# A change to a kernel

A Trainium2 kernel in raw Bass. Each change is traced through the code before it is run; then its result is given, and at the end why.

## The kernel

This version passes the check below. Parts that the changes do not touch are left out, as marked.

~~~python
from contextlib import ExitStack
import concourse.bass as bass
from concourse import mybir
F32 = mybir.dt.float32
F32R = mybir.dt.float32r
BF16 = mybir.dt.bfloat16
I32 = mybir.dt.int32
ALU = mybir.AluOpType
ACT = mybir.ActivationFunctionType
AX = mybir.AxisListType
P = 128
BANK = 512
PADS = P
LN_EPS = 1e-5
LOWEST = -3.0e38
def wait(eng, sem, n):
    if not isinstance(n, int) or n > 0:
        eng.wait_ge(sem, n)
def xattn_moe(nc, x, ctx, Wq, Wk, Wv, Wo, bo, gate_w, gate_b, w1, b1, w3, b3, w2, b2,
              sw1, sb1, sw3, sb3, sw2, sb2, out):
    B, N, D = x.shape
    _, NK, DC = ctx.shape
    INNER = Wq.shape[1]
    DH = 64
    HEADS = INNER // DH
    E, _, H = w1.shape
    TOP = 2
    T = B * N
    NT = T // P
    TPB = N // P
    KD = D // P
    HK = HEADS * NK
    NJ = INNER // P
    BK = B * NK
    KC = [(0, P), (P, DC - P)]
    SCALE = DH ** -0.5
# ... lines 37 to 53 stand in the diff
    def tiles_of(rows):
        return rows[0:T, :].rearrange("(b p j) d -> p b j d", p=P, j=TPB)
    x_tiles = tiles_of(x.rearrange("b n d -> (b n) d"))
    out_tiles = tiles_of(out)
    xn2_dram = nc.dram_tensor("xn2_scratch", [T + PADS, D], F32, kind="Internal").ap()
    acc_dram = [nc.dram_tensor(f"acc{i}_scratch", [T + PADS, D], F32, kind="Internal").ap() for i in range(2)]
    slots_dram = nc.dram_tensor("slots_scratch", [BLOCKS * P, 2], I32, kind="Internal").ap()
    xn2_tiles = tiles_of(xn2_dram)
    acc_tiles = [tiles_of(a) for a in acc_dram]
    stack = ExitStack()
    with stack:
        def sb(name, shape, dt, on=stack):
            return on.enter_context(nc.sbuf_tensor(name, shape, dt))
        def sem(name):
            return stack.enter_context(nc.semaphore(name))
# ... lines 69 to 79 left out
        pre = ExitStack()
# ... lines 81 to 89 left out
        yrow = sb("yrow", [P, YRING, D], F32)
        ws13h = sb("ws13h", [P, KD, 2 * H], F32R)
        ws2h = sb("ws2h", [P, KH, D], F32R)
        raw = ExitStack()
# ... lines 94 to 96 left out
        ws13l = sb("ws13l", [P, KD, 2 * H], F32R)
        ws2l = sb("ws2l", [P, KH, D], F32R)
        bs13 = sb("bs13", [P, 2 * H], F32)
        init = ExitStack()
# ... lines 101 to 111 stand in the diff
        wkl = sb("wkl", [P, 2, INNER], F32R, pre)
# ... lines 113 to 124 stand in the diff
        xTl = sb("xTl", [P, 2, D], F32R, att)
        st1 = sb("st1", [P, 2, 6], F32, att)
        mv1 = sb("mv1", [P, 2, 2], F32, att)
        rs1 = sb("rs1", [P, 2, 2], F32, att)
        nm1 = sb("nm1", [P, 2, 1], F32, att)
        pre = ExitStack()
        raw = ExitStack()
# ... lines 132 to 156 left out
        marked = sb("marked", [P, TOP, 8, E], F32, att)
        mark = sb("mark", [P, TOP, 8, E], F32, att)
        score = sb("score", [P, 8, E], F32, att)
        biased = sb("biased", [P, 8, E], F32, att)
        chosen = sb("chosen", [P, 8 + 1, E], BF16, att)
# ... lines 162 to 167 stand in the diff
        math = ExitStack()
        sb("below_math", [P, (E - 2) * KD * 2 * H], F32, math)
        rest_marked = sb("rest_marked", [P, TOP, NREST, E], F32, math)
        rest_mark = sb("rest_mark", [P, TOP, NREST, E], F32, math)
# ... lines 172 to 177 left out
        passed8 = sb("passed8", [P, NU, E], F32, math)
        begin8 = sb("begin8", [P, NU, E], F32, math)
        units = sb("units", [P, 4, NU], F32, math)
        sums8 = sb("sums8", [P, 3, E], F32, math)
# ... lines 182 to 196 stand in the diff
        hid = sb("hid", [P, 2, H3], F32)
        hTh = sb("hTh", [P, H3], F32R)
        hTl = sb("hTl", [P, H3], F32R)
        uv = sb("uv", [P, 2, H], F32)
        logits = sb("logits", [P, NT, E], F32)
        tri = sb("tri", [P, P], BF16)
# ... lines 203 to 209 left out
        ps = stack.enter_context(nc.psum_tensor("ps", [P, 8, BANK], F32))
        def f32(ap):
            return ap.bitcast(F32)
# ... lines 213 to 236 left out
        pad2_zero = sem("pad2_zero")
        const_ok = sem("const_ok")
        table_out = sem("table_out")
        zero_out = sem("zero_out")
# ... lines 241 to 255 left out
        xTl_ok = sem("xTl_ok")
# ... lines 257 to 267 left out
        O_ok = sem("O_ok")
# ... lines 269 to 276 left out
        xn2_out = sems("xn2_out")
        T2_ok = sem("T2_ok")
        xn2T_ok = sem("xn2T_ok")
        R_ok = sem("R_ok")
        lg_ok = sem("lg_ok")
        rt = sem("rt")
        rt_sub = sem("rt_sub")
        rt_exp = sem("rt_exp")
        chosen_ok = sem("chosen_ok")
        rank_ok = sem("rank_ok")
        slot_ok = sem("slot_ok")
        eid_ok = sem("eid_ok")
        rank_copied = sem("rank_copied")
        empty_raw = sem("empty_raw")
# ... lines 291 to 298 stand in the diff
        gather_in = [sem(f"gather_in{i}") for i in range(RING)]
        X_ok = sem("X_ok")
# ... lines 301 to 305 left out
        h_ok = sem("h_ok")
        H_ok = sem("H_ok")
# ... lines 308 to 317 stand in the diff
        out_ok = sem("out_ok")
        all_out = sem("all_out")
        y_out = sems("y_out")
        NALL = NT + NU
        def steps(n, lead, lag, body, begun=None):
            for s in range(-lead if begun is None else begun, n + lag):
                body(s, s % 2)
# ... lines 325 to 330 left out
        LAG = 4
        def unit_steps(eng, body, begun=0):
            r0 = (R0 + LAG + RING) // RING * RING
            r1 = r0 + (R1 - r0) // RING * RING
            for s in range(begun, r0):
                body(s, s % RING)
            loop(eng, r0, r1, lambda s, m: body(s, m, True), RING)
            for s in range(r1, NALL + LAG):
# ... lines 339 to 346 stand in the diff
            return len([i for i in range(NALL) if not R0 <= i < R1 and i < t and i % RING == t % RING])
        def has(t, n):
            return not isinstance(t, int) or 0 <= t < n
# ... lines 350 to 370 left out
        def _(sp):
            def tile_step(s, par):
                t = s + 3
                if has(t, NT):
                    wait(sp, xn_ok, t - 1)
                    sp.dma_start(xin[:, (par + 1) % 2, :], x_tiles[:, t // TPB, t % TPB, :]).then_inc(x_in[(par + 1) % 2], 16)
                t = s - 5
                if has(t, NT):
                    wait(sp, xn2_ok, t + 1)
                    sp.dma_start(xn2_tiles[:, t // TPB, t % TPB, :], xn2[:, (par + 1) % 2, :]).then_inc(xn2_out[(par + 1) % 2], 16)
                t = s - 4
                if has(t, NT):
                    wait(sp, x2_ok, t + 1)
                    sp.dma_start(acc_tiles[0][:, t // TPB, t % TPB, :], x2[:, par, :]).then_inc(x2_out[par], 16)
                t = s - 2
                if has(t, NT):
                    wait(sp, x2_ok, t - 1)
                    sp.dma_start(xres[:, par, :], x_tiles[:, t // TPB, t % TPB, :]).then_inc(xres_in[par], 16)
# ... lines 389 to 402 left out
            sp.dma_start(bs13[:, 0:H], sb1.rearrange("(a d) -> a d", a=1).to_broadcast([P, H])).then_inc(small_in, 16)
            sp.dma_start(bs13[:, H:2 * H], sb3.rearrange("(a d) -> a d", a=1).to_broadcast([P, H])).then_inc(small_in, 16)
            sp.dma_start(ws13[:, :, 0:H], sw1.rearrange("(k p) h -> p k h", p=P)).then_inc(sw_in, 16)
            sp.dma_start(ws13[:, :, H:2 * H], sw3.rearrange("(k p) h -> p k h", p=P)).then_inc(sw_in, 16)
            sp.wait_ge(raw2_zero, 1)
            sp.dma_start(ws2[:, 0:KH - 1, :], sw2[0:(KH - 1) * P, :].rearrange("(c p) d -> p c d", p=P)).then_inc(sw_in, 16)
            sp.dma_start(ws2[0:HR, KH - 1, :], sw2[(KH - 1) * P:H, :]).then_inc(sw_in, 16)
            sp.dma_start(ws2[HR:HR + 1, KH - 1, :], sb2.rearrange("(a d) -> a d", a=1)).then_inc(sw_in, 16)
# ... lines 411 to 447 stand in the diff
                                 b[e, :].rearrange("(a h) -> a h", a=1).to_broadcast([P, H])).then_inc(b13_in, 16)
            def unit_slots(u):
# ... lines 450 to 472 stand in the diff
            sp.wait_ge(Y_ok, R1)
# ... lines 474 to 480 stand in the diff
                    sp.dma_start(sums[:, i, q, :, :], acc_tiles[i][:, b, j:j + QUAD, :]).then_inc(sums_in[q], 16)
            for q in range(NT // QUAD):
                b, j = divmod(q * QUAD, TPB)
                sp.wait_ge(out_ok, q + 1)
                sp.dma_start(out_tiles[:, b, j:j + QUAD, :], sums[:, 0, q, :, :]).then_inc(all_out, 16)
            sp.wait_ge(all_out, 16 * (NT // QUAD))
        @block.gpsimd
        def _(pool):
# ... lines 489 to 492 left out
            pool.memset(ws2[:, KH - 1, :], 0.0).then_inc(raw2_zero, 1)
# ... lines 494 to 496 left out
            pool.iota(record[:, :, :, 0].rearrange("p (b j) k -> p b j k", j=TPB), pattern=[[N, B], [1, TPB], [0, TOP]], base=0,
                      channel_multiplier=TPB).then_inc(const_ok, 1)
# ... lines 499 to 503 left out
            def tile_step(s, par):
                t = s + 1
                if has(t, NT):
                    p = (par + 1) % 2
                    wait(pool, mv1_ok, t + 1)
                    wait(pool, xn_ok, t - 1)
                    pool.tensor_tensor(rs1[:, p, 0:1], mv1[:, p, 1:2], eps[:, :], ALU.add).then_inc(eps1_ok, 1)
                    wait(pool, eps1_ok, t + 1)
                    pool.tensor_tensor(rs1[:, p, 1:2], rs1[:, p, 0:1], minus_half[:, :], ALU.pow).then_inc(rstd1_ok, 1)
                    wait(pool, rstd1_ok, t + 1)
                    pool.tensor_scalar(nm1[:, p, :], mv1[:, p, 0:1], rs1[:, p, 1:2], -1.0, ALU.mult,
                                       ALU.mult).then_inc(nm1_ok, 1)
                t = s - 5
                if has(t, NT):
                    p = (par + 1) % 2
                    wait(pool, mv2_ok, t + 1)
                    wait(pool, xn2_ok, t - 1)
                    pool.tensor_tensor(rs2[:, p, 0:1], mv2[:, p, 1:2], eps[:, :], ALU.add).then_inc(eps2_ok, 1)
                    wait(pool, eps2_ok, t + 1)
                    pool.tensor_tensor(rs2[:, p, 1:2], rs2[:, p, 0:1], minus_half[:, :], ALU.pow).then_inc(rstd2_ok, 1)
                    wait(pool, rstd2_ok, t + 1)
                    pool.tensor_scalar(nm2[:, p, :], mv2[:, p, 0:1], rs2[:, p, 1:2], -1.0, ALU.mult,
                                       ALU.mult).then_inc(nm2_ok, 1)
                t = s - 2
                if has(t, NT):
                    p = par
                    wait(pool, inv_ok, t + 1)
                    heads = prob[:, p, :].rearrange("p (h k) -> p h k", k=NK)
                    pool.tensor_tensor(heads, heads, hinv[:, p, :].unsqueeze(2).to_broadcast([P, HEADS, NK]),
                                       ALU.mult).then_inc(norm_ok, 1)
# ... lines 534 to 537 left out
            for c, (kind, j) in enumerate(w_plan):
                if (kind, j) == ("V", 1):
                    pool.wait_ge(bo_hi, 1)
                    pool.tensor_tensor(bol[0:1, :], bo_row[0:1, :], f32(boh[0:1, :]), ALU.subtract).then_inc(bo_lo, 1)
# ... lines 542 to 549 left out
            pool.memset(yrow[:, :, :], 0.0).then_inc(zero_ok, 1)
            pool.memset(ones[:, :], 1.0).then_inc(const_ok, 1)
            pool.memset(tri[:, :], 1.0).then_inc(const_ok, 1)
# ... lines 553 to 555 left out
            pool.iota(unit_no[:, :], pattern=[[1, NU]], base=0, channel_multiplier=0, allow_small_or_imprecise_dtypes=True).then_inc(const_ok, 1)
            pool.iota(carry[:, :], pattern=[[T, E]], base=0, channel_multiplier=0, allow_small_or_imprecise_dtypes=True).then_inc(const_ok, 1)
            pool.iota(region[:, :], pattern=[[T, E]], base=0, channel_multiplier=0, allow_small_or_imprecise_dtypes=True).then_inc(const_ok, 1)
            pool.memset(chosen[:, 8, :], 0.0).then_inc(const_ok, 1)
            pool.wait_ge(const_ok, 14)
            pool.affine_select(out=tri[:, :], in_=tri[:, :], compare_op=ALU.is_gt, fill=0.0, base=0,
                               pattern=[[1, P]], channel_multiplier=-1).then_inc(const_ok, 1)
            pool.affine_select(out=upto[:, :, :], in_=upto[:, :, :], compare_op=ALU.is_ge, fill=0.0, base=0,
                               pattern=[[1, E], [-1, E]], channel_multiplier=0).then_inc(const_ok, 1)
            def scatter_record(t, k):
                wait(pool, scat_out[k], 16 * t)
                pool.indirect_dma_start(slots_dram, bass.IndirectOffsetOnAxis(ap=slot[:, k, t:t + 1], axis=0),
                                        record[:, t, k, :], None).then_inc(scat_out[k], 16)
            def begin_step(s, par):
                tile_step(s, par)
                for g, (a, b) in enumerate(GROUPS):
                    t = a + s - (b + 6 + STAGES)
                    if a <= t < b:
# ... lines 574 to 579 stand in the diff
                if s == 4:
                    pool.tensor_tensor(ws13l[:, 1, :], ws13[:, 1, :], f32(ws13h[:, 1, :]), ALU.subtract).then_inc(sw_lo, 1)
                if s == 5:
                    pool.wait_ge(sw_hi, 2)
                    pool.tensor_tensor(ws2l[:, :, :], ws2[:, :, :], f32(ws2h[:, :, :]), ALU.subtract).then_inc(sw_lo, 1)
            pool.wait_ge(table_out, 16)
            steps(NT, 1, 5, begin_step, begun=1)
            for half in xn2_out + x2_out:
# ... lines 588 to 597 stand in the diff
                    scatter_record(t, k)
            def gather(u):
                m = (R0 + u) % RING
                pool.wait_ge(slots_in[u % RING], 16 * (u // RING) + 16)
                pool.wait_ge(X_ok, R0 + u - RING + 1)
                pool.indirect_dma_start(xrow[:, m, :], None, xn2_dram,
                                        bass.IndirectOffsetOnAxis(ap=slots[:, u, 0:1], axis=0)).then_inc(gather_in[m], 16)
            def scatter_add(u):
# ... lines 606 to 608 left out
                pool.indirect_dma_start(acc_dram[u % 2], bass.IndirectOffsetOnAxis(ap=slots[:, u, 0:1], axis=0),
                                        yrow[:, m % YRING, :], None, compute_op=ALU.add).then_inc(y_out[u % 2], 16)
            ahead = RING - 2
# ... lines 612 to 618 stand in the diff
                    gather(u + ahead)
        @block.scalar
        def _(act):
            def tile_step(s, par):
                t = s - 6
                if has(t, NT):
# ... lines 625 to 627 left out
                    act.activation(xn2T[:, p, :], ps[:, 0, 0:D], ACT.Copy).then_inc(xn2T_ok, 1)
                t = s - 5
                if has(t, NT):
# ... lines 631 to 633 left out
                    wait(act, xn2_out[p], before(t))
# ... lines 635 to 672 left out
            def high(kind, j):
                if j < NJ:
                    for sem_in, n in {"K": ((wk_in, 32),), "V": ((wv_in, 32),), "O": ((wo_in, 16),)}[kind]:
                        act.wait_ge(sem_in, n)
                    for out_, in_ in zip(w_pieces(kind, j, "high"), w_pieces(kind, j, "raw")):
                        last = act.activation(out_, in_, ACT.Copy)
                    last.then_inc(pre_w_hi, 1)
            for c, (kind, j, i) in enumerate(plan):
                bank = ps[:, c % 8, :]
# ... lines 682 to 705 left out
                elif kind == "V":
                    if j == 0:
# ... lines 708 to 710 left out
                        act.activation(boh[0:1, :], bo_row[0:1, :], ACT.Copy).then_inc(bo_hi, 1)
# ... lines 712 to 719 left out
                else:
                    leave(c, Uh[:, 2 * i:2 * i + 2, j, :], bank.rearrange("p (b d) -> p b d", b=2)).then_inc(pre_act, 1)
# ... lines 722 to 724 left out
            def zero_rows(rows):
                act.dma_start(rows, yrow[:, 0:rows.shape[1], :]).then_inc(zero_out, 16)
            def begin_step(s, par):
# ... lines 728 to 757 stand in the diff
                    if is_routed(t, routed):
# ... lines 759 to 770 stand in the diff
                if has(t, NALL):
                    p = m % 2
                    wait(act, X_ok, t + 1)
                    wait(act, UV_ok, t - 1)
                    act.activation(uxTh[:, p, :], ps[:, 0, 0:D], ACT.Copy).then_inc(uxTh_ok, 1)
                t = s - 3
                if has(t, NALL):
                    wait(act, H_ok, t + 1)
                    wait(act, Y_ok, t)
                    act.activation(hTh[:, :], ps[:, 5, 0:H3], ACT.Copy).then_inc(hTh_ok, 1)
                t = s - 2
                if has(t, NALL):
# ... lines 783 to 792 stand in the diff
            def heads(ap):
                return ap.rearrange("p (h k) -> p h k", k=NK)
            linked = [0]
            def link(ins):
                linked[0] += 1
                ins.then_inc(rt, 1)
                dve.wait_ge(rt, linked[0])
            def route(stage, g, a, b, marked, mark, score, biased, chosen, v, rank):
                n = b - a
                def over_e(ap):
                    return ap.unsqueeze(2).to_broadcast([P, n, E])
                def over_t(ap):
                    return ap.unsqueeze(1).to_broadcast([P, n, E])
                def best(k):
                    link(dve.tensor_reduce(v[:, 3, :], biased, AX.X, ALU.max))
                    link(dve.tensor_tensor(marked[:, 0, :, :], biased, over_e(v[:, 3, :]), ALU.is_ge))
                    link(dve.tensor_tensor(marked[:, 0, :, :], marked[:, 0, :, :], over_t(pref[:, :]), ALU.mult))
                    link(dve.tensor_reduce(v[:, 3, :], marked[:, 0, :, :], AX.X, ALU.max))
                    link(dve.tensor_tensor(mark[:, k, :, :], marked[:, 0, :, :], over_e(v[:, 3, :]), ALU.is_equal))
                if stage == 0:
                    link(dve.tensor_reduce(v[:, 0, :], logits[:, a:b, :], AX.X, ALU.max))
                    dve.tensor_tensor(marked[:, 0, :, :], logits[:, a:b, :], over_e(v[:, 0, :]), ALU.subtract).then_inc(rt_sub, 1)
                elif stage == 1:
                    dve.wait_ge(rt_exp, g + 1)
                    link(dve.tensor_reduce(v[:, 1, :], score, AX.X, ALU.add))
                    link(dve.reciprocal(v[:, 2, :], v[:, 1, :]))
                    link(dve.tensor_tensor(score, score, over_e(v[:, 2, :]), ALU.mult))
                    link(dve.tensor_tensor(biased, score, over_t(gateb_bc[:, :]), ALU.add))
                elif stage == 2:
                    best(0)
                elif stage == 3:
                    link(dve.scalar_tensor_tensor(out=biased, in0=mark[:, 0, :, :], scalar=LOWEST, in1=biased,
                                                  op0=ALU.mult, op1=ALU.add))
                    best(1)
                elif stage == 4:
                    dve.tensor_tensor(chosen[:, 0:n, :], mark[:, 0, :, :], mark[:, 1, :, :], ALU.add).then_inc(chosen_ok, 1)
                    link(dve.tensor_tensor(marked, mark, score.unsqueeze(1).to_broadcast([P, TOP, n, E]), ALU.mult))
                    link(dve.tensor_reduce(record[:, a:b, :, 1].rearrange("p t k -> p k t").bitcast(F32), marked, AX.X, ALU.add))
                else:
                    link(dve.tensor_tensor(biased, rank[:, 0:n, :], over_t(carry[:, :]), ALU.add))
                    link(dve.tensor_tensor(carry[:, :], rank[:, n, :], carry[:, :], ALU.add))
                    link(dve.tensor_tensor(marked, mark, biased.unsqueeze(1).to_broadcast([P, TOP, n, E]), ALU.mult))
                    link(dve.tensor_reduce(v[:, 4:6, :], marked, AX.X, ALU.add))
                    dve.tensor_copy(slot[:, :, a:b], v[:, 4:6, :]).then_inc(slot_ok, 1)
            def tile_step(s, par):
# ... lines 838 to 858 left out
                if has(t, NT):
# ... lines 860 to 867 left out
                    dve.tensor_tensor(heads(prob[:, p, 0:HS * NK]), scores[:, 0:HS, :],
                                      hmax[:, p, 0:HS].unsqueeze(2).to_broadcast([P, HS, NK]),
                                      ALU.subtract).then_inc(sub_ok, 1)
                t = s
                if has(t, NT):
# ... lines 873 to 875 left out
                    dve.tensor_tensor(xTl[:, p, :], ps[:, 0, 0:D], f32(xTh[:, p, :]), ALU.subtract).then_inc(xTl_ok, 1)
                t = s - 3
                if has(t, NT):
                    p = (par + 1) % 2
                    for h in range(2):
                        cols = slice(h * BANK, (h + 1) * BANK)
                        wait(dve, pTh_ok, 2 * t + h + 1)
                        dve.tensor_tensor(pTl[:, p, cols], ps[:, 3 + h, :], f32(pTh[:, p, cols]),
                                          ALU.subtract).then_inc(pTl_ok, 1)
# ... lines 885 to 891 stand in the diff
                    wait(dve, O_ok, t + 1)
                    wait(dve, xres_in[p], before(t) + 16)
                    wait(dve, x2_out[p], before(t))
                    wait(dve, xn2_ok, t - 1)
                    dve.tensor_tensor(x2[:, p, :], ps[:, 5, 0:D], xres[:, p, :], ALU.add).then_inc(x2_ok, 1)
# ... lines 897 to 902 left out
            dve.tensor_scalar(empty[:, :, 0], empty[:, :, 0], P - 1, T, ALU.bitwise_and, ALU.bitwise_or).then_inc(empty_ok, 1)
# ... lines 904 to 912 left out
            for c, (kind, j, i) in enumerate(plan):
                bank = ps[:, c % 8, :]
# ... lines 915 to 941 left out
            def begin_step(s, par):
                tile_step(s, par)
                for g, (a, b) in enumerate(GROUPS):
                    stage = s - (b + 6)
                    if stage == 0 and g == 0:
                        dve.wait_ge(const_ok, 16)
# ... lines 948 to 964 stand in the diff
                    wait(dve, uxTh_ok, t + 1)
                    wait(dve, UV_ok, t - 1)
                    dve.tensor_tensor(uxTl[:, p, :], ps[:, 0, 0:D], f32(uxTh[:, p, :]), ALU.subtract).then_inc(uxTl_ok, 1)
                t = s - 3
                if has(t, NALL):
                    wait(dve, hTh_ok, t + 1)
                    wait(dve, Y_ok, t)
                    dve.tensor_tensor(hTl[:, :], ps[:, 5, 0:H3], f32(hTh[:, :]), ALU.subtract).then_inc(hTl_ok, 1)
                t = s - 1
                if has(t, NALL):
# ... lines 975 to 983 left out
                    wait(dve, z_ok, t)
                    dve.tensor_tensor(uv[:, :, :], ps[:, 1 + 2 * p:3 + 2 * p, 0:H], bias, ALU.add).then_inc(bias_ok, 1)
# ... lines 986 to 993 stand in the diff
                    dve.wait_ge(sums_in[q], 32)
                    if q < NA // QUAD:
                        dve.tensor_tensor(both[0], both[0], both[1], ALU.add).then_inc(out_ok, 1)
                    else:
                        z0 = (q - NA // QUAD) * QUAD
                        dve.tensor_tensor(both[0], both[0], both[1], ALU.add).then_inc(sums_ok, 1)
                        dve.wait_ge(sums_ok, q - NA // QUAD + 1)
# ... lines 1001 to 1013 stand in the diff
            def rest(stage):
                route(stage, len(GROUPS), REST[0], REST[1], rest_marked[:, :, :, :], rest_mark[:, :, :, :], rest_score[:, :, :],
                      rest_biased[:, :, :], rest_chosen[:, :, :], rest_v[:, :, :],
                      ps[:, 7, 0:(NREST + 1) * E].rearrange("p (t e) -> p t e", e=E))
# ... lines 1018 to 1020 left out
            dve.wait_ge(rank_ok, len(GROUPS) + 1)
# ... lines 1022 to 1025 left out
            passed, begun, local, block_no = (units[:, i, :] for i in range(4))
# ... lines 1027 to 1048 left out
        def _(pe):
# ... lines 1050 to 1058 left out
            for c, (kind, j, i) in enumerate(plan):
                cols = slice(j * P, (j + 1) * P)
                bank = ps[:, c % 8, :]
# ... lines 1062 to 1082 left out
                else:
                    pe.wait_ge(pre_w_lo, w_number["O", j] + 1)
                    pe.wait_ge(pre_dve, number["V", j, 0] + 1)
                    for b in range(2):
# ... lines 1087 to 1089 left out
                        if j == 0:
                            pe.wait_ge(bo_lo, 1)
                            pe.matmul(bank[:, b * D:(b + 1) * D], head0[0:1, :], boh[0:1, :], start=False, stop=False)
                            last = pe.matmul(bank[:, b * D:(b + 1) * D], head0[0:1, :], bol[0:1, :], start=False, stop=True)
                last.then_inc(pre_pe, 1)
            pe.wait_ge(pre_act, NPRE)
# ... lines 1096 to 1102 stand in the diff
                                     chosen[:, t:t + 1, :].to_broadcast([P, n - t, E]), start=False, stop=(t == n - 1),
                                     skip_group_check=True)
                return last
            def tile_step(s, par):
# ... lines 1107 to 1113 left out
                if has(t, NT):
                    wait(pe, xTl_ok, t + 1)
# ... lines 1116 to 1126 left out
                if has(t, NT):
                    scores(t, (par + 1) % 2, 1).then_inc(S_ok, 1)
                t = s
                if has(t, NT):
                    p = par
                    wait(pe, xn_ok, t + 1)
                    wait(pe, xTl_ok, t)
                    wait(pe, lg_ok, t - 5)
# ... lines 1135 to 1138 left out
                if has(t, NT):
                    p = (par + 1) % 2
                    wait(pe, norm_ok, t + 1)
                    for h in range(2):
                        wait(pe, pTl_ok, 2 * t + h - 1)
                        for i in range(NJ // 2):
                            j = h * (NJ // 2) + i
                            last = pe.transpose(ps[:, 3 + h, i * P:(i + 1) * P], prob[:, p, j * P:(j + 1) * P], ident[:, :])
                        last.then_inc(PT_ok, 1)
# ... lines 1148 to 1154 stand in the diff
                    p = par
                    b = t // TPB
                    wait(pe, pTl_ok, 2 * t + 2)
                    wait(pe, x2_ok, t)
                    product(ps[:, 5, 0:D],
                            lambda k, part: (pTh, pTl)[part][:, p, k * P:(k + 1) * P],
                            lambda k, part: (Uh, Ul)[part][:, bass.ds(b, 1), k, :].rearrange("p a d -> p (a d)"),
                            NJ).then_inc(O_ok, 1)
                t = s - 5
                if has(t, NT):
                    p = (par + 1) % 2
                    wait(pe, xn2_ok, t + 1)
                    wait(pe, lg_ok, t)
                    wait(pe, xTl_ok, s + 1 if has(s, NT) else NT)
                    for g, (a, b) in enumerate(GROUPS):
                        if s == b + 6 + STAGES - 1:
                            pe.wait_ge(rank_copied, g + 1)
# ... lines 1172 to 1175 left out
            def unit_step(s, m, routed=None):
# ... lines 1177 to 1179 left out
                    return parts[part][:, bass.ds(e, 1), k, cols].rearrange("p a n -> p (a n)")
                e_uv = e_y = None
# ... lines 1182 to 1188 stand in the diff
                    if e_uv is None:
                        both = pe.value_load(step_experts[0:1, bass.ds(s - R0, 1)], min_val=0, max_val=E * E - 1)
                    e_y = both // E
                t = s - 4
                if has(t, NALL):
                    p = m % 2
                    wait(pe, hTl_ok, t + 1)
# ... lines 1196 to 1202 stand in the diff
                    product(ps[:, 6 + p, 0:D],
                            lambda k, part: (hTh, hTl)[part][:, k * P:(k + 1) * P],
                            lambda k, part: weights(w2s, e_y, k, part, slice(0, D)), KH).then_inc(Y_ok, 1)
                t = s
                if has(t, NALL):
                    if is_routed(t, routed):
                        wait(pe, gather_in[m], 16 * ((t - R0) // RING) + 16)
# ... lines 1210 to 1260 left out
~~~

## The check

Each version is built for the chip and then run in the instruction-level simulator with its race detector on. The run must end, and the outputs must be finite and agree with the reference within bounds. A version can fail by a data race, a semaphore race, a deadlock, NaN or inf, wrong values, a read of memory that it has not written, or a refusal by the build. The simulator fills memory that was never written with NaN and refuses most reads of bytes that still belong to an earlier tile.

## Change 1, to the kernel above

~~~diff
--- before.py
+++ after.py
@@ -37,17 +37,18 @@
     HS = 8
     H3 = 3 * P
     KH = H3 // P
+    EARLY13, EARLY2 = 5, 6
     HR = H - (KH - 1) * P
     NU = TOP * NT + E - 1
     RING = 8
     YRING = 4
     QUAD = 4
-    NA = 20
+    NA = 16
     NB = NT - NA
     R0, R1 = NA, NA + NU
-    GROUPS = ((0, 8), (8, 16))
-    REST = (16, NT)
-    NREST = NT - 16
+    GROUPS = ((0, 8), (8, 16), (16, 22))
+    REST = (22, NT)
+    NREST = NT - 22
     STAGES = 6
     BLOCKS = E * NT + E
     assert HK == 2 * BANK and BK == 2 * P and D == 2 * P and NK == 64 and HR < P
@@ -101,11 +102,11 @@
         empty = sb("empty", [P, BLOCKS, 2], I32, init)
         init.close()
         att = ExitStack()
-        Ah = sb("Ah", [P, B, KD, HK], F32R, att)
-        Al = sb("Al", [P, B, KD, HK], F32R, att)
         pre = ExitStack()
+        sb("A_of_batch0", [P, 2 * KD * HK], F32, pre)
         wq_sb = sb("wq_sb", [P, KD, INNER], F32, pre)
         wkh = sb("wkh", [P, 2, INNER], F32R, pre)
+        sb("A_of_batch1", [P, 2 * KD * HK], F32, pre)
         raw = ExitStack()
         wk_raw = sb("wk_raw", [P, 2, INNER], F32, raw)
         raw.close()
@@ -113,12 +114,14 @@
         wqTh = sb("wqTh", [P, 2, D], F32R, pre)
         wqTl = sb("wqTl", [P, 2, D], F32R, pre)
         kTh = sb("kTh", [P, 2, 2, BK], F32R, pre)
+        sb("A_of_batch2", [P, 2 * KD * HK], F32, pre)
         kTl = sb("kTl", [P, 2, 2, BK], F32R, pre)
         ctx_sb = sb("ctx_sb", [P, 2, DC], F32, pre)
         zeros = sb("zeros", [P, 2 * 2 * BK], F32, pre)
         pre.close()
-        Uh = sb("Uh", [P, B, NJ, D], F32R, att)
-        Ul = sb("Ul", [P, B, NJ, D], F32R, att)
+        AU = sb("AU", [P, B, 4, KD * HK], F32R, att)
+        Ah, Al = (AU[:, :, i, :].rearrange("p b (k n) -> p b k n", k=KD) for i in (0, 1))
+        Uh, Ul = (AU[:, :, i, :].rearrange("p b (j d) -> p b j d", j=NJ) for i in (2, 3))
         xin = sb("xin", [P, 2, D], F32, att)
         xn = sb("xn", [P, 2, D], F32, att)
         xTh = sb("xTh", [P, 2, D], F32R, att)
@@ -162,6 +165,15 @@
         rank = sb("rank", [P, 8 + 1, E], F32, att)
         gv = sb("gv", [P, 6, 8], F32, att)
         att.close()
+        raw = ExitStack()
+        w13_raw = sb("w13_raw", [P, E, KD, 2 * H], F32, raw)
+        w2_raw = sb("w2_raw", [P, E, KH, D], F32, raw)
+        raw.close()
+        tail = ExitStack()
+        zrow = sb("zrow", [P, NB, D], F32, tail)
+        tail.close()
+        w13l = sb("w13l", [P, E, KD, 2 * H], F32R)
+        w2l = sb("w2l", [P, E, KH, D], F32R)
         tail = ExitStack()
         sums = sb("sums", [P, 2, NT // QUAD, QUAD, D], F32, tail)
         tail.close()
@@ -182,15 +194,6 @@
         math.close()
         w13h = sb("w13h", [P, E, KD, 2 * H], F32R)
         w2h = sb("w2h", [P, E, KH, D], F32R)
-        raw = ExitStack()
-        w2_raw = sb("w2_raw", [P, E, KH, D], F32, raw)
-        w13_raw = sb("w13_raw", [P, E, KD, 2 * H], F32, raw)
-        raw.close()
-        w2l = sb("w2l", [P, E, KH, D], F32R)
-        tail = ExitStack()
-        zrow = sb("zrow", [P, NB, D], F32, tail)
-        tail.close()
-        w13l = sb("w13l", [P, E, KD, 2 * H], F32R)
         b13 = sb("b13", [P, E, 2 * H], F32)
         uxTh = sb("uxTh", [P, 2, D], F32R)
         uxTl = sb("uxTl", [P, 2, D], F32R)
@@ -291,8 +294,10 @@
         empty_ok = sem("empty_ok")
         scat_out = [sem(f"scat_out{k}") for k in range(TOP)]
         slots_in = [sem(f"slots_in{i}") for i in range(RING)]
-        raw_in = [sem(f"raw_in{e}") for e in range(E)]
-        w_hi = sem("w_hi")
+        raw13_in = [sem(f"raw13_in{e}") for e in range(E)]
+        raw2_in = [sem(f"raw2_in{e}") for e in range(E)]
+        w13_hi = sem("w13_hi")
+        w2_hi = sem("w2_hi")
         w_lo = sem("w_lo")
         b13_in = sem("b13_in")
         xrow_in = [sem(f"xrow_in{i}") for i in range(RING)]
@@ -308,10 +313,9 @@
         hTh_ok = sem("hTh_ok")
         hTl_ok = sem("hTl_ok")
         Y_ok = sem("Y_ok")
-        x2_in = [sem(f"x2_in{i}") for i in range(YRING)]
-        sum_row_ok = sem("sum_row_ok")
+        shared_row_ok = sem("shared_row_ok")
         y_ok = sem("y_ok")
-        sum_row_out = [sem(f"sum_row_out{i}") for i in range(YRING)]
+        shared_row_out = [sem(f"shared_row_out{i}") for i in range(YRING)]
         z_row_ok = sem("z_row_ok")
         sums_in = [sem(f"sums_in{q}") for q in range(NT // QUAD)]
         sums_ok = sem("sums_ok")
@@ -339,8 +343,6 @@
                 body(s, s % RING)
         def is_routed(t, routed):
             return R0 <= t < R1 if isinstance(t, int) else routed
-        def is_shared(t, routed):
-            return has(t, NALL) and not is_routed(t, routed)
         def shared_tile(t):
             return t if t < R0 else t - NU
         def loads_before(t):
@@ -411,37 +413,40 @@
             tile_step(-1, 1)
             sp.wait_ge(pre_pe, NPRE)
             sp.wait_ge(pre_dve, NPRE)
-            steps(NT, 3, 5, tile_step, begun=0)
+            def load_w13(e):
+                sp.wait_ge(O_ok, TPB if e < EARLY13 else 2 * TPB)
+                sp.dma_start(w13_raw[:, e, :, 0:H], w1[e, :, :].rearrange("(k p) h -> p k h", p=P)).then_inc(raw13_in[e], 16)
+                sp.dma_start(w13_raw[:, e, :, H:2 * H], w3[e, :, :].rearrange("(k p) h -> p k h", p=P)).then_inc(raw13_in[e], 16)
+            def load_w2(e):
+                sp.wait_ge(pad2_zero, 1 if e < EARLY2 else 2)
+                sp.dma_start(w2_raw[:, e, 0:KH - 1, :], w2[e, 0:(KH - 1) * P, :].rearrange("(c p) d -> p c d", p=P)).then_inc(raw2_in[e], 16)
+                sp.dma_start(w2_raw[0:HR, e, KH - 1, :], w2[e, (KH - 1) * P:H, :]).then_inc(raw2_in[e], 16)
+                sp.dma_start(w2_raw[HR:HR + 1, e, KH - 1, :], b2[e, :].rearrange("(a d) -> a d", a=1)).then_inc(raw2_in[e], 16)
+            def begin_step(s, par):
+                tile_step(s, par)
+                if s in (13, 14, 15, 16, 17):
+                    load_w13(s - 13)
+                if s in (21, 22, 23):
+                    load_w13(s - 16)
+                if 24 <= s < 24 + EARLY2:
+                    load_w2(s - 24)
+                if s in (31, 32):
+                    load_w2(s - 25)
+                if s == 20:
+                    for half in xn2_out:
+                        sp.wait_ge(half, 16 * RING // 2)
+                    for t in range(RING):
+                        shared_x(t)
             def shared_x(t):
                 m, i = t % RING, shared_tile(t)
                 wait(sp, X_ok, t - RING + 1)
                 sp.dma_start(xrow[:, m, :], xn2_tiles[:, i // TPB, i % TPB, :]).then_inc(xrow_in[m], 16)
-            def shared_x2(t):
-                m = t % YRING
-                wait(sp, sum_row_out[m], 16 * (t // YRING))
-                sp.dma_start(yrow[:, m, :], acc_tiles[0][:, t // TPB, t % TPB, :]).then_inc(x2_in[m], 16)
-            def shared_sum(t):
-                m = t % YRING
-                sp.wait_ge(sum_row_ok, t + 1)
-                sp.dma_start(acc_tiles[0][:, t // TPB, t % TPB, :], yrow[:, m, :]).then_inc(sum_row_out[m], 16)
+            steps(NT, 3, 5, begin_step, begun=0)
             for half in xn2_out + x2_out:
                 sp.wait_ge(half, before(NT))
-            sp.wait_ge(zero_out, 176)
-            for t in range(RING):
-                shared_x(t)
-                if t < YRING:
-                    shared_x2(t)
             sp.wait_ge(O_ok, NT)
             sp.wait_ge(lg_ok, NT)
             sp.wait_ge(x2_ok, NT)
-            for e in range(E):
-                sp.dma_start(w13_raw[:, e, :, 0:H], w1[e, :, :].rearrange("(k p) h -> p k h", p=P)).then_inc(raw_in[e], 16)
-                sp.dma_start(w13_raw[:, e, :, H:2 * H], w3[e, :, :].rearrange("(k p) h -> p k h", p=P)).then_inc(raw_in[e], 16)
-                sp.dma_start(w2_raw[:, e, 0:KH - 1, :], w2[e, 0:(KH - 1) * P, :].rearrange("(c p) d -> p c d", p=P)).then_inc(raw_in[e], 16)
-                if e == 0:
-                    sp.wait_ge(pad2_zero, 1)
-                sp.dma_start(w2_raw[0:HR, e, KH - 1, :], w2[e, (KH - 1) * P:H, :]).then_inc(raw_in[e], 16)
-                sp.dma_start(w2_raw[HR:HR + 1, e, KH - 1, :], b2[e, :].rearrange("(a d) -> a d", a=1)).then_inc(raw_in[e], 16)
             for e in range(E):
                 for i, b in enumerate((b1, b3)):
                     sp.dma_start(b13[:, e, i * H:(i + 1) * H],
@@ -450,23 +455,12 @@
                 wait(sp, slots_in[u % RING], 16 * (u // RING))
                 row = sp.value_load(unit_row[0:1, u:u + 1], min_val=0, max_val=(BLOCKS - 1) * P)
                 sp.dma_start(slots[:, u, :], slots_dram[bass.ds(row, P), :]).then_inc(slots_in[u % RING], 16)
-            for s in range(4, NA + LAG + 1):
-                if s == NA - 4:
-                    sp.wait_ge(eid_ok, 1)
-                    for half in scat_out:
-                        sp.wait_ge(half, 16 * NT)
-                    for u in range(RING):
-                        unit_slots(u)
-                t = s + 4
-                if RING <= t < NA:
-                    shared_x(t)
-                t = s - 5
-                if 0 <= t < NA:
-                    shared_sum(t)
-                t = s - 2
-                if YRING <= t < NA:
-                    shared_x2(t)
-            for u in range(RING, NU):
+            for t in range(RING, NA):
+                shared_x(t)
+            sp.wait_ge(eid_ok, 1)
+            for half in scat_out:
+                sp.wait_ge(half, 16 * NT)
+            for u in range(NU):
                 unit_slots(u)
             for t in range(R1, NALL):
                 shared_x(t)
@@ -474,7 +468,7 @@
             sp.wait_ge(y_out[0], 16 * len(range(0, NU, 2)))
             sp.wait_ge(y_out[1], 16 * len(range(1, NU, 2)))
             for m in range(YRING):
-                sp.wait_ge(sum_row_out[m], 16 * len(range(m, NA, YRING)))
+                sp.wait_ge(shared_row_out[m], 16 * len(range(m, NA, YRING)))
             for q in range(NT // QUAD):
                 b, j = divmod(q * QUAD, TPB)
                 for i in range(2):
@@ -574,6 +568,12 @@
                         pool.wait_ge(slot_ok, g + 1)
                         for k in range(TOP):
                             scatter_record(t, k)
+                if s == 22:
+                    pool.wait_ge(O_ok, 2 * TPB)
+                    pool.memset(w2_raw[:, 0:EARLY2, KH - 1, :], 0.0).then_inc(pad2_zero, 1)
+                if s == 30:
+                    pool.wait_ge(O_ok, 3 * TPB)
+                    pool.memset(w2_raw[:, EARLY2:E, KH - 1, :], 0.0).then_inc(pad2_zero, 1)
                 if s == 3:
                     pool.wait_ge(sw_hi, 1)
                     pool.tensor_tensor(ws13l[:, 0, :], ws13[:, 0, :], f32(ws13h[:, 0, :]), ALU.subtract)
@@ -588,10 +588,14 @@
                 pool.wait_ge(half, before(NT))
             pool.wait_ge(O_ok, NT)
             pool.wait_ge(lg_ok, NT)
-            pool.memset(w2_raw[:, :, KH - 1, :], 0.0).then_inc(pad2_zero, 1)
             pool.memset(hid[:, :, H:H3], 0.0).then_inc(hid_one, 1)
             pool.wait_ge(hid_one, 1)
             pool.memset(hid[:, :, H:H + 1], 1.0).then_inc(hid_one, 1)
+            for g, (a, b) in enumerate(GROUPS):
+                pool.wait_ge(slot_ok, g + 1)
+                for t in range(max(a, a + NT + 5 - (b + 6 + STAGES)), b):
+                    for k in range(TOP):
+                        scatter_record(t, k)
             pool.wait_ge(slot_ok, len(GROUPS) + 1)
             for t in range(*REST):
                 for k in range(TOP):
@@ -612,7 +616,7 @@
             for u in range(ahead):
                 gather(u)
             for m in range(YRING):
-                pool.wait_ge(sum_row_out[m], 16 * len(range(m, NA, YRING)))
+                pool.wait_ge(shared_row_out[m], 16 * len(range(m, NA, YRING)))
             for u in range(NU):
                 scatter_add(u)
                 if u + ahead < NU:
@@ -728,30 +732,43 @@
                 for g, (a, b) in enumerate(GROUPS):
                     if s == b + 6 + 1:
                         act.wait_ge(rt_sub, g + 1)
-                        act.activation(score[:, :, :], marked[:, 0, :, :], ACT.Exp).then_inc(rt_exp, 1)
+                        act.activation(score[:, 0:b - a, :], marked[:, 0, 0:b - a, :], ACT.Exp).then_inc(rt_exp, 1)
                 tile_step(s, par)
+                if 31 <= s < 31 + EARLY13:
+                    high13(s - 31)
                 if s == 1:
                     act.wait_ge(sw_in, 80)
                     act.activation(ws13h[:, :, :], ws13[:, :, :], ACT.Copy).then_inc(sw_hi, 1)
                 if s == 2:
                     act.activation(ws2h[:, :, :], ws2[:, :, :], ACT.Copy).then_inc(sw_hi, 1)
-                if s < 9:
-                    zero_rows(acc_dram[1].rearrange("(p n) d -> p n d", p=P)[:, 4 * s:min(4 * s + 4, NT + 1), :])
-                if s in (9, 10):
-                    zero_rows((acc_dram[0], xn2_dram)[s - 9][T:T + PADS, :].unsqueeze(1))
+                if s < NB // QUAD:
+                    b, j = divmod(NA + s * QUAD, TPB)
+                    zero_rows(acc_tiles[1][:, b, j:j + QUAD, :])
+                if 8 <= s < 11:
+                    zero_rows((acc_dram[0], xn2_dram, acc_dram[1])[s - 8][T:T + PADS, :].unsqueeze(1))
+            def high13(e):
+                act.wait_ge(raw13_in[e], 32)
+                if e < EARLY13:
+                    act.wait_ge(O_ok, 3 * TPB)
+                if e == E - 2:
+                    act.wait_ge(eid_ok, 1)
+                for k in range(KD):
+                    act.activation(w13h[:, e, k, :], w13_raw[:, e, k, :], ACT.Copy).then_inc(w13_hi, 1)
+            def high2(e):
+                act.wait_ge(raw2_in[e], 48)
+                flat = [a[:, e, :, :].rearrange("p c d -> p (c d)") for a in (w2h, w2_raw)]
+                act.activation(flat[0], flat[1], ACT.Copy).then_inc(w2_hi, 1)
             act.wait_ge(zero_ok, 1)
             steps(NT, 1, 6, begin_step, begun=0)
             act.wait_ge(rt_sub, len(GROUPS) + 1)
             act.activation(rest_score[:, :, :], rest_marked[:, 0, :, :], ACT.Exp).then_inc(rt_exp, 1)
-            def high(e):
-                act.wait_ge(raw_in[e], 80)
-                if e == E - 2:
-                    act.wait_ge(eid_ok, 1)
-                for k in range(KD):
-                    act.activation(w13h[:, e, k, :], w13_raw[:, e, k, :], ACT.Copy).then_inc(w_hi, 1)
-                flat = [a[:, e, :, :].rearrange("p c d -> p (c d)") for a in (w2h, w2_raw)]
-                act.activation(flat[0], flat[1], ACT.Copy).then_inc(w_hi, 1)
+            def shared_z(t):
+                act.wait_ge(shared_row_ok, t + 1)
+                act.dma_start(acc_tiles[1][:, t // TPB, t % TPB, :], yrow[:, t % YRING, :]).then_inc(shared_row_out[t % YRING], 16)
             def unit_step(s, m, routed=None):
+                t = s - 5
+                if isinstance(t, int) and 0 <= t < NA:
+                    shared_z(t)
                 t = s - 4
                 if has(t, NALL):
                     y = m % YRING
@@ -759,12 +776,16 @@
                         u = t - R0
                         wait(act, Y_ok, t + 1)
                         if isinstance(u, int) and u < YRING:
-                            act.wait_ge(sum_row_out[y], 16 * len(range(y, NA, YRING)))
+                            act.wait_ge(shared_row_out[y], 16 * len(range(y, NA, YRING)))
                         else:
                             wait(act, y_out[m % 2], 16 * ((s - R0 - 6) // 2))
                         act.activation(yrow[:, y, :], ps[:, 6 + m % 2, 0:D], ACT.Copy,
                                        scale=slots[:, bass.ds(u, 1), 1].bitcast(F32)).then_inc(y_ok, 1)
-                    elif t >= R1:
+                    elif t < R0:
+                        wait(act, Y_ok, t + 1)
+                        wait(act, shared_row_out[y], 16 * (t // YRING))
+                        act.activation(yrow[:, y, :], ps[:, 6 + m % 2, 0:D], ACT.Copy).then_inc(shared_row_ok, 1)
+                    else:
                         wait(act, Y_ok, t + 1)
                         act.activation(zrow[:, t - R1, :], ps[:, 6 + m % 2, 0:D], ACT.Copy).then_inc(z_row_ok, 1)
                 t = s
@@ -783,10 +804,14 @@
                     p = m % 2
                     wait(act, z_ok, t + 1)
                     act.activation(hid[:, p, 0:H], hid[:, p, 0:H], ACT.Silu).then_inc(h_ok, 1)
-                if isinstance(s, int) and 2 <= s < 2 + E:
-                    high(s - 2)
+                if isinstance(s, int) and 1 <= s < 1 + E // 2:
+                    high2(2 * s - 2)
+                    high2(2 * s - 1)
+                if isinstance(s, int) and 5 <= s < 5 + E - EARLY13:
+                    high13(s - 5 + EARLY13)
             act.wait_ge(lg_ok, NT)
             act.wait_ge(hid_one, 2)
+            act.wait_ge(zero_out, 16 * (NB // QUAD + 3))
             unit_steps(act, unit_step)
         @block.vector
         def _(dve):
@@ -885,7 +910,7 @@
                 for g, (a, b) in enumerate(GROUPS):
                     if s == b + 6 + STAGES - 1:
                         dve.wait_ge(rank_ok, g + 1)
-                        dve.tensor_copy(rank[:, :, :].rearrange("p t e -> p (t e)"), ps[:, 0, 0:(b - a + 1) * E]).then_inc(rank_copied, 1)
+                        dve.tensor_copy(rank[:, 0:b - a + 1, :].rearrange("p t e -> p (t e)"), ps[:, 0, 0:(b - a + 1) * E]).then_inc(rank_copied, 1)
                 t = s - 4
                 if has(t, NT):
                     p = par
@@ -948,17 +973,25 @@
                     if stage == STAGES - 1:
                         dve.wait_ge(rank_copied, g + 1)
                     if 0 <= stage < STAGES:
-                        route(stage, g, a, b, marked[:, :, :, :], mark[:, :, :, :], score[:, :, :], biased[:, :, :],
-                              chosen[:, :, :], gv[:, :, :], rank[:, :, :])
+                        n = b - a
+                        if stage == 0 and n < 8:
+                            link(dve.memset(chosen[:, n, :], 0.0))
+                        route(stage, g, a, b, marked[:, :, 0:n, :], mark[:, :, 0:n, :], score[:, 0:n, :], biased[:, 0:n, :],
+                              chosen[:, :, :], gv[:, :, 0:n], rank[:, :, :])
+                if 33 <= s < 33 + EARLY13:
+                    low13(s - 33)
+            def low13(e):
+                for k in range(KD):
+                    wait(dve, w13_hi, KD * e + k + 1)
+                    last = dve.tensor_tensor(w13l[:, e, k, :], w13_raw[:, e, k, :], f32(w13h[:, e, k, :]), ALU.subtract)
+                last.then_inc(w_lo, 1)
+            def low2(e):
+                wait(dve, w2_hi, e + 1)
+                flat = [a[:, e, :, :].rearrange("p c d -> p (c d)") for a in (w2l, w2_raw, w2h)]
+                dve.tensor_tensor(flat[0], flat[1], f32(flat[2]), ALU.subtract).then_inc(w_lo, 1)
             dve.wait_ge(small_in, 80)
             steps(NT, 2, 6, begin_step, begun=0)
             def unit_step(s, m, routed=None):
-                t = s - 4
-                if is_shared(t, routed) and t < R0:
-                    p, y = m % 2, m % YRING
-                    wait(dve, Y_ok, t + 1)
-                    wait(dve, x2_in[y], 16 * (t // YRING) + 16)
-                    dve.tensor_tensor(yrow[:, y, :], ps[:, 6 + p, 0:D], yrow[:, y, :], ALU.add).then_inc(sum_row_ok, 1)
                 t = s
                 if has(t, NALL):
                     p = m % 2
@@ -986,8 +1019,10 @@
                     wait(dve, bias_ok, t + 1)
                     wait(dve, H_ok, t - 1)
                     dve.tensor_tensor(hid[:, p, 0:H], uv[:, 0, :], uv[:, 1, :], ALU.mult).then_inc(z_ok, 1)
-                if isinstance(s, int) and 5 <= s < 5 + 2 * E and s % 2:
-                    low(s // 2 - 2)
+                if isinstance(s, int) and 4 <= s < 4 + E:
+                    low2(s - 4)
+                if isinstance(s, int) and 4 + E <= s < 4 + E + E - EARLY13:
+                    low13(s - 4 - E + EARLY13)
                 q = s - NALL - LAG + NT // QUAD if isinstance(s, int) else -1
                 if q >= 0:
                     both = [sums[:, i, q, :, :].rearrange("p a d -> p (a d)") for i in range(2)]
@@ -1001,13 +1036,6 @@
                         dve.wait_ge(z_row_ok, z0 + QUAD)
                         dve.tensor_tensor(both[0], both[0], zrow[:, z0:z0 + QUAD, :].rearrange("p a d -> p (a d)"),
                                           ALU.add).then_inc(out_ok, 1)
-            def low(e):
-                for k in range(KD):
-                    wait(dve, w_hi, 3 * e + k + 1)
-                    dve.tensor_tensor(w13l[:, e, k, :], w13_raw[:, e, k, :], f32(w13h[:, e, k, :]), ALU.subtract)
-                wait(dve, w_hi, 3 * e + 3)
-                flat = [a[:, e, :, :].rearrange("p c d -> p (c d)") for a in (w2l, w2_raw, w2h)]
-                dve.tensor_tensor(flat[0], flat[1], f32(flat[2]), ALU.subtract).then_inc(w_lo, 1)
             dve.wait_ge(lg_ok, NT)
             dve.wait_ge(O_ok, NT)
             link(dve.memset(rest_chosen[:, NREST, :], 0.0))
@@ -1096,7 +1124,7 @@
             pe.wait_ge(pre_dve, NPRE)
             pe.wait_ge(small_in, 80)
             def ranks(bank, chosen, n):
-                pe.matmul(ps[:, bank, 0:(n + 1) * E], tri[:, :], chosen[:, :, :].rearrange("p t e -> p (t e)"), start=True, stop=False,
+                pe.matmul(ps[:, bank, 0:(n + 1) * E], tri[:, :], chosen[:, 0:n + 1, :].rearrange("p t e -> p (t e)"), start=True, stop=False,
                           skip_group_check=True)
                 for t in range(n):
                     last = pe.matmul(ps[:, bank, (t + 1) * E:(n + 1) * E], ones[:, :],
@@ -1148,7 +1176,7 @@
                 for g, (a, b) in enumerate(GROUPS):
                     if s == b + 6 + STAGES - 1:
                         pe.wait_ge(chosen_ok, g + 1)
-                        pe.wait_ge(xTl_ok, s + 1)
+                        pe.wait_ge(xTl_ok, min(s + 1, NT))
                         ranks(0, chosen, b - a).then_inc(rank_ok, 1)
                 t = s - 4
                 if has(t, NT):
@@ -1182,7 +1210,7 @@
                 if is_routed(s - 1, routed):
                     if isinstance(s, int) and s - 1 == R0:
                         pe.wait_ge(eid_ok, 1)
-                        pe.wait_ge(w_lo, E)
+                        pe.wait_ge(w_lo, 2 * E)
                     both = pe.value_load(step_experts[0:1, bass.ds(s - R0, 1)], min_val=0, max_val=E * E - 1)
                     e_uv = both % E
                 if is_routed(s - 4, routed):
@@ -1196,7 +1224,7 @@
                     if is_routed(t - 2, routed):
                         wait(pe, y_ok, t - 1 - R0)
                     elif t < R0 + 2:
-                        wait(pe, sum_row_ok, t - 1)
+                        wait(pe, shared_row_ok, t - 1)
                     else:
                         wait(pe, z_row_ok, t - 1 - R1)
                     w2s = (w2h, w2l) if is_routed(t, routed) else (ws2h, ws2l)
~~~

### Trace

1. The diff, hunk by hunk.
- Constants: EARLY13=5, EARLY2=6, NA 20→16, GROUPS gains (16, 22), REST=(22, NT).
- SBUF: Ah/Al/Uh/Ul become slices of one AU, per batch. Placeholders are placed among the `pre` buffers. w13_raw/w2_raw, zrow and w13l/w2l move below w13h/w2h.
- Semaphores: raw_in splits into raw13_in/raw2_in, w_hi into w13_hi/w2_hi. x2_in and sum_row_* go; shared_row_ok/shared_row_out come. is_shared goes.
- SP: weight loads and the first RING shared_x move into begin_step; shared_x2 and shared_sum go; unit_slots come after the shared_x loads of tiles RING to NA-1.
- Pool: two pad memsets at s==22 and s==30, and a remainder loop of scatter_record.
- ACT: Exp on b-a tiles, high13 at s=31..35, fewer zero_rows, shared_z.
- DVE: rank copy sliced to n+1 and route to n, chosen memset when n<8, low13/low2.
- PE: chosen sliced to n+1, `min(s + 1, NT)`, w_lo 2*E, shared_row_ok.

2. Sizes. The removed `s < 9` zeroing in fours up to NT+1 rows gives NT=32, and the old `zero_out` 176 = 11*16 agrees. BK=2P with NK=64 gives B=4, so TPB=8 and HK=1024. load_w13 covers e=0..7 (s=13..17, 21..23), so E=8. NU=71 and NB=16.

3. AU. A batch is 4*2048*4 = 32768 bytes; four make 131072, the same total as the four old tensors. The placeholders are 16384 bytes each, and wq_sb+wkh fill bytes 16384..32768. Of the buffers in `pre`, A-slices of batches 0 to 2 therefore meet only placeholders, and U-slices meet the others, as U did before. The last readers of those buffers are in lines left out.

4. Can early weight loads overwrite live AU bytes? H is not printed; let it be h. w13_raw for e<5 takes 5*2*2h*4 = 80h bytes. Since HR=h-256<128, h≤383 and 80h≤30640, under 32768. `sp.wait_ge(O_ok, TPB if e < EARLY13 else 2 * TPB)` covers batch 0. PE issues a tile's scores before its O, and matmuls complete in program order, so O_ok=8 also retires the A reads. For e=5..7, 128h≤49024 is below 65536, with O_ok=16. w2_raw for e<6 ends at 128h+18432, below 65536 only if h≤368; h is unseen, though 341 would fit.

5. Early high13 writes w13h for e<5 at offset 128h+24576 onward. With h=341 that is 68224..95504, inside batch 2, and `act.wait_ge(O_ok, 3 * TPB)` closes it. The subtraction in low13 is in place at identical addresses and follows w13_hi.

6. SP stalls. At s=13 SP waits for O_ok 8, produced by PE step 11. xin for tile 11 was issued at SP s=8, xres for tile 7 at s=9, and the x2 store of tile 5 at s=9. All precede the wait. At s=24 SP waits for pad2_zero, which Pool gives at s=22 after O_ok 16; Pool's LayerNorm work there needs xin tile 23, issued at SP s=20. No cycle arises.

7. shared_x at SP s=20 waits for xn2_out at 64 per half, while up to eight stores per half were issued. Can a later store fill the count? ACT does `wait(act, xn2_out[p], before(t))` before rewriting the buffer, so stores of one half are serial and 64 means tiles 0..7 have landed.

8. DVE route windows: stage = s-(b+6), so g0 runs s=14..19, g1 s=22..27, g2 s=28..33. They do not overlap, so the shared marked/mark/score buffers are used by one group at a time. For g2, n=6; chosen[:, 6, :] is zeroed at s=28, after rank_copied 2 was awaited at s=27, so PE is no longer reading chosen. PE's slice of n+1=7 rows matches (n+1)*E=56 columns. At s=33 xTl_ok is capped at 32, which is reachable.

9. Pool's record scatter uses another window: `t = a + s - (b + 6 + STAGES)`, one t per group per step.
- g0: t = s-20, s=20..27, t=0..7.
- g1: t = 8+s-28, s=28..35, t=8..15.
- g2: t = 16+s-34, from s=34, t=16, 17, 18 up to the last step s=36.
The remainder loop begins at max(16, 16+37-34)=19 and gives 19..21; for g0 and g1 it starts at 17 and is empty. Every tile appears once. Is the order still rising by one?

10. It is not: g1 and g2 overlap at s=34 and 35. The routine is:
`wait(pool, scat_out[k], 16 * t)` followed by the indirect DMA with `.then_inc(scat_out[k], 16)`.
The wait for tile t needs t earlier scatters on that k.
- s=33: t=13 is issued, 14 scatters in all per k.
- s=34, g1: t=14 waits for 224, which 14 scatters give; issued, 15 in all, final value 240.
- s=34, g2: t=16. slot_ok 3 arrives, because DVE finishes stage 5 at s=33 without needing Pool's step 34. Then k=0 waits for 256 with only 240 ever coming.
Tile 15, the missing increment, is issued by the same Pool queue at s=35, behind this wait.

11. Could another increment lift scat_out to 256? SP waits for `16 * NT` = 512 per half, matching exactly 32 scatters from scatter_record. The printed lines have no other increment. The old groups, (0,8) and (8,16), gave windows 20..27 and 28..35, which met without overlapping; 8-tile spacing kept t rising. Group 2 is only six long, so its start at 34 comes two steps early.

12. Consequences. Pool stops at s=34, before later scatters, the hid memsets and all gathers. At s=35 ACT then waits for nm2_ok, and SP for xn2_ok. Nothing restarts Pool.

13. The rest, briefly. zero_out totals 4+3=7 DMAs, and ACT waits 16*7. w_lo gets one per low13 and one per low2, so 2*E=16. y rows: ACT waits for shared_row_out before reuse. zrow over w13l is written only after Y_ok passes R1. No fault shows in these.

14. Weighing: the overlap in step 10 is arithmetic and holds on every schedule, while the open layout points (h, hidden `pre` readers) are only possible. The forecast is a hang on Pool at s=34, waiting for scat_out[0]≥256 with 240 reachable.

Verdict before the run: it deadlocks (chance of passing: 3 in 100).

### Result

The version failed with a data race.

~~~text
PsumBankConflict: PSUM bank conflict (core 0): DVE READ(ps) and the earlier PE WRITE(ps) both use PSUM bank 0, partitions 0-31, and nothing orders them: the earlier instruction is PE instruction #1797 and engine DVE is only synchronized with PE instructions through #1782.
Prior Instruction I-10303 :  PE Matmult out=[dt.float32@ps_set+48:[[4096, 128], [1, 8]]] in=[dt.bfloat16@chosen_set+40:[[72, 128], [1, 8]], dt.bfloat16@ones_set:[[128, 128], [1, 128]]] start_tensor_calc=False stop_tensor_calc=True tile_size=(128, 128) tile_position=(0, 0)  update:S[rank_ok]++1
Current Instruction I-6638 : DVE TensorCopy wait:S[R_ok]>=28 out=[dt.float32@logits_set+216:[[256, 128], [1, 8]]] in=[dt.float32@ps_set:[[4096, 128], [1, 8]]]  update:S[lg_ok]++1
~~~

## Why change 1 failed

Another version passed the same check. Against the failing version:

~~~diff
--- before.py
+++ after.py
@@ -556,18 +556,22 @@
                                pattern=[[1, P]], channel_multiplier=-1).then_inc(const_ok, 1)
             pool.affine_select(out=upto[:, :, :], in_=upto[:, :, :], compare_op=ALU.is_ge, fill=0.0, base=0,
                                pattern=[[1, E], [-1, E]], channel_multiplier=0).then_inc(const_ok, 1)
+            def scattered_by(step):
+                done = 0
+                for s in range(step + 1):
+                    routed = max([b for _, b in GROUPS if b + 6 + STAGES <= s], default=0)
+                    done = min(routed, done + (1 if s < NT else 2))
+                return done
             def scatter_record(t, k):
                 wait(pool, scat_out[k], 16 * t)
                 pool.indirect_dma_start(slots_dram, bass.IndirectOffsetOnAxis(ap=slot[:, k, t:t + 1], axis=0),
                                         record[:, t, k, :], None).then_inc(scat_out[k], 16)
             def begin_step(s, par):
                 tile_step(s, par)
-                for g, (a, b) in enumerate(GROUPS):
-                    t = a + s - (b + 6 + STAGES)
-                    if a <= t < b:
-                        pool.wait_ge(slot_ok, g + 1)
-                        for k in range(TOP):
-                            scatter_record(t, k)
+                for t in range(scattered_by(s - 1), scattered_by(s)):
+                    pool.wait_ge(slot_ok, 1 + [t < b for a, b in GROUPS].index(True))
+                    for k in range(TOP):
+                        scatter_record(t, k)
                 if s == 22:
                     pool.wait_ge(O_ok, 2 * TPB)
                     pool.memset(w2_raw[:, 0:EARLY2, KH - 1, :], 0.0).then_inc(pad2_zero, 1)
@@ -591,11 +595,6 @@
             pool.memset(hid[:, :, H:H3], 0.0).then_inc(hid_one, 1)
             pool.wait_ge(hid_one, 1)
             pool.memset(hid[:, :, H:H + 1], 1.0).then_inc(hid_one, 1)
-            for g, (a, b) in enumerate(GROUPS):
-                pool.wait_ge(slot_ok, g + 1)
-                for t in range(max(a, a + NT + 5 - (b + 6 + STAGES)), b):
-                    for k in range(TOP):
-                        scatter_record(t, k)
             pool.wait_ge(slot_ok, len(GROUPS) + 1)
             for t in range(*REST):
                 for k in range(TOP):
@@ -1177,6 +1176,7 @@
                     if s == b + 6 + STAGES - 1:
                         pe.wait_ge(chosen_ok, g + 1)
                         pe.wait_ge(xTl_ok, min(s + 1, NT))
+                        pe.wait_ge(lg_ok, s - 5)
                         ranks(0, chosen, b - a).then_inc(rank_ok, 1)
                 t = s - 4
                 if has(t, NT):
~~~

The PE write is the last matmul of `ranks(0, chosen, b - a)` for the new group (16, 22): `chosen_set+40` is t=5 and `ps_set+48` is column (t+1)*8. It runs at PE step 33. The DVE read copies tile 27's logits (`logits_set+216` = 27*8, `R_ok>=28`) from columns 0:8 of bank 0. Before `ranks`, PE waits for `chosen_ok` and `pe.wait_ge(xTl_ok, min(s + 1, NT))`. The old groups rank at s=19 and 27, needing 20 and 28, values that only that same DVE step gives. At s=33 the cap gives 32, reached at DVE step 31, so nothing there covers tile 27's copy. PE's `wait(pe, lg_ok, t)` at step 32 asks only for 27; its `wait(pe, lg_ok, t - 5)` lies under `has(t, NT)` and is skipped from s=32.

`pe.wait_ge(lg_ok, s - 5)` asks for 28, exactly that copy, and cures the race. The code decides the missing order; the Trainium skill's PSUM page says two engines on one bank and quadrant at once raise `PSUM_COLLISION`. A chip is exposed to that, and to `ranks` with `start=True` overwriting the logits before the copy. Only this schedule's conflict was run.

The trace in hindsight. Step 8 went wrong: "At s=33 xTl_ok is capped at 32, which is reachable." It tested whether the wait ends, not what the wait had ordered. Comparing s=19 and 27, where `s + 1` ties PE to the same DVE step, with s=33, where 32 is two steps old, showed the loss. `wait(pe, lg_ok, t - 5)`, guarding PE's work for t=s, gave the clue that bank 0 also holds logits; the logits copy itself is not printed.

Steps 9 and 10 stand on recount: at s=34 group 2's t=16 waits for 256 while 15 scatters give 240, and tile 15 is queued behind. That hang was not run. The passing version lacks it: `scattered_by` issues 0..21 in rising order, 16 scatters by s=33, then 18, 20 and 22 by s=36. Step 14 ranked the hang first, though DVE's tile 27 copy belongs to step 33 and needs nothing from Pool's step 34.

To carry over. When a wait's count is capped with `min` so that a later loop step can reach it, work out which other engine's step the capped value proves. Then list every read of the shared PSUM bank that the uncapped value used to cover.
